# Weight-buffer release and down-projection completion signalling in the expert loop of a hand-synchronised attention + MoE kernel

A Trainium2 kernel in raw Bass, reviewed for correctness before it was run.

## The reference

~~~python
import numpy as np
import jax
import jax.numpy as jnp
def _softmax(x, axis=-1):
    return jax.nn.softmax(x, axis=axis)
def _gelu(x):
    return jax.nn.gelu(x, approximate=True)
def _silu(x):
    return jax.nn.silu(x)
def _sigmoid(x):
    return jax.nn.sigmoid(x)
def _layernorm(x, axis=-1, eps=1e-05):
    m = jnp.mean(x, axis=axis, keepdims=True)
    v = jnp.var(x, axis=axis, keepdims=True)
    return (x - m) / jnp.sqrt(v + eps)
def _scatter_add(tgt, idx, src, axis=0):
    return tgt.at[idx].add(src)
def _segment_sum(src, seg, n):
    return jax.ops.segment_sum(src, seg, n)
kernel_name = 'mk_xattn_ffn_d1_seqx_r4_0881f4'
def setup_inputs(seed: int=0):
    np.random.seed(seed)
    _w = jnp.asarray
    def _rec_inputs():
        import jax
        import jax.numpy as jnp
        _rk = jax.random.key(seed)
        x = 0.5 + 0.2887 * jax.random.normal(jax.random.fold_in(_rk, 1), (4, 512, 512), jnp.float32)
        _lenS = 512 - jax.random.randint(jax.random.fold_in(_rk, 7), (4,), 0, max(1, 512 // 4) + 1, jnp.int32)
        _lenS2 = 512 - jax.random.randint(jax.random.fold_in(_rk, 8), (4,), 0, max(1, 512 // 4) + 1, jnp.int32)
        _ctx_512P = jax.random.normal(jax.random.fold_in(_rk, 11), (4, 16, 128), jnp.float32)
        _ctx_512c = jax.random.dirichlet(jax.random.fold_in(_rk, 511), 0.3 * jnp.ones((16,), jnp.float32), (4, 512))
        _ctx_512t = jnp.einsum('bsk,bkd->bsd', _ctx_512c, _ctx_512P)
        _ctx_512t = _ctx_512t * jax.lax.rsqrt(jnp.mean(jnp.square(_ctx_512t)) + 1e-12) * 0.953939
        ctx_512 = -0.000392918 + 0.999932 * (_ctx_512t + 0.3 * jax.random.normal(jax.random.fold_in(_rk, 611), (4, 512, 128), jnp.float32))
        return (x, ctx_512)
    x, ctx_512 = _rec_inputs()
    def _L0_xattn_setup():
        import jax, jax.numpy as jnp
        import numpy as np
        B, N, D = (16, 512, 128)
        H = 4
        TOP_K_RATIO = 0.3
        key = jax.random.key(seed)
        k1, k2, k3, k4 = jax.random.split(key, 4)
        h = jax.random.normal(k1, (B, N, D), dtype=jnp.float32)
        adj_raw = jax.random.uniform(k2, (B, N, N), dtype=jnp.float32)
        lim = 1.0 / np.sqrt(D)
        Wq = jax.random.uniform(k3, (D, D), minval=-lim, maxval=lim, dtype=jnp.float32)
        Wk = jax.random.uniform(k4, (D, D), minval=-lim, maxval=lim, dtype=jnp.float32)
        gamma_raw = jnp.float32(-0.85)
        return {'h': h, 'adj_raw': adj_raw, 'Wq': Wq, 'Wk': Wk, 'gamma_raw': gamma_raw}
    _L0_xattn_all = _L0_xattn_setup()
    _L0_xattn_in = {k: v for k, v in _L0_xattn_all.items() if k in ('Wq', 'Wk', 'gamma_raw')}
    del _L0_xattn_all
    def _L0_ffn_setup():
        import jax, jax.numpy as jnp
        import numpy as np
        ALPHA = 1.702
        LIMIT = 7.0
        TOP_K = 4
        B, S, H = (1, 256, 512)
        E, D = (16, 512)
        key = jax.random.key(seed)
        ks = jax.random.split(key, 7)
        s = 0.02
        return {'hidden_states': jax.random.normal(ks[0], (B, S, H), dtype=jnp.float32), 'router_weight': jax.random.normal(ks[1], (E, H), dtype=jnp.float32) * s, 'router_bias': jax.random.normal(ks[2], (E,), dtype=jnp.float32) * s, 'gate_up_proj': jax.random.normal(ks[3], (E, H, 2 * D), dtype=jnp.float32) * s, 'gate_up_proj_bias': jax.random.normal(ks[4], (E, 2 * D), dtype=jnp.float32) * s, 'down_proj': jax.random.normal(ks[5], (E, D, H), dtype=jnp.float32) * s, 'down_proj_bias': jax.random.normal(ks[6], (E, H), dtype=jnp.float32) * s}
    _L0_ffn_all = _L0_ffn_setup()
    _L0_ffn_in = {k: v for k, v in _L0_ffn_all.items() if k in ('router_weight', 'router_bias', 'gate_up_proj', 'gate_up_proj_bias', 'down_proj', 'down_proj_bias')}
    del _L0_ffn_all
    return {'x': x, 'ctx_512': ctx_512, 'L0_xattn_Wq': _L0_xattn_in['Wq'], 'L0_xattn_Wk': _L0_xattn_in['Wk'], 'L0_xattn_gamma_raw': _L0_xattn_in['gamma_raw'], 'L0_ffn_router_weight': _L0_ffn_in['router_weight'], 'L0_ffn_router_bias': _L0_ffn_in['router_bias'], 'L0_ffn_gate_up_proj': _L0_ffn_in['gate_up_proj'], 'L0_ffn_gate_up_proj_bias': _L0_ffn_in['gate_up_proj_bias'], 'L0_ffn_down_proj': _L0_ffn_in['down_proj'], 'L0_ffn_down_proj_bias': _L0_ffn_in['down_proj_bias']}
def reference(x, ctx_512, L0_xattn_Wq, L0_xattn_Wk, L0_xattn_gamma_raw, L0_ffn_router_weight, L0_ffn_router_bias, L0_ffn_gate_up_proj, L0_ffn_gate_up_proj_bias, L0_ffn_down_proj, L0_ffn_down_proj_bias):
    import jax
    import jax.numpy as jnp
    def _L0_xattn_ref(h, adj_raw, Wq, Wk, gamma_raw):
        import jax, jax.numpy as jnp
        import numpy as np
        B, N, D = (16, 512, 128)
        H = 4
        TOP_K_RATIO = 0.3
        b, n, dm = h.shape
        d = dm // H
        Q = (h @ Wq.T).reshape(b, n, H, d).transpose(0, 2, 1, 3)
        K = (h @ Wk.T).reshape(b, n, H, d).transpose(0, 2, 1, 3)
        sim = jnp.einsum('bhnd,bhmd->bnm', Q, K) / (jnp.sqrt(jnp.float32(d)) * H)
        k = max(1, int(n * TOP_K_RATIO))
        topk_vals = jax.lax.top_k(sim, k)[0]
        threshold = topk_vals[:, :, -1:]
        sparse_mask = (sim >= threshold).astype(sim.dtype)
        A_learned = jax.nn.sigmoid(sim) * sparse_mask
        A_learned = (A_learned + jnp.swapaxes(A_learned, -1, -2)) * 0.5
        gamma = jax.nn.sigmoid(gamma_raw)
        return (1.0 - gamma) * adj_raw + gamma * A_learned
    def _L0_ffn_ref(hidden_states, router_weight, router_bias, gate_up_proj, gate_up_proj_bias, down_proj, down_proj_bias):
        import jax, jax.numpy as jnp
        import numpy as np
        ALPHA = 1.702
        LIMIT = 7.0
        TOP_K = 4
        B, S, H = (1, 256, 512)
        E, D = (16, 512)
        batch, seq, hdim = hidden_states.shape
        x = hidden_states.reshape(-1, hdim)
        T = x.shape[0]
        logits = x @ router_weight.T + router_bias
        top_val, top_idx = jax.lax.top_k(logits, TOP_K)
        top_val = jax.nn.softmax(top_val, axis=-1)
        router_scores = jnp.zeros_like(logits).at[jnp.arange(T)[:, None], top_idx].set(top_val)
        gate_up = jnp.einsum('th,ehd->etd', x, gate_up_proj) + gate_up_proj_bias[:, None, :]
        gate = gate_up[..., ::2]
        up = gate_up[..., 1::2]
        gate = jnp.minimum(gate, LIMIT)
        up = jnp.clip(up, -LIMIT, LIMIT)
        glu = gate * jax.nn.sigmoid(gate * ALPHA)
        out = jnp.einsum('etd,edh->eth', (up + 1.0) * glu, down_proj) + down_proj_bias[:, None, :]
        out = out * router_scores.T[:, :, None]
        out = out.sum(axis=0)
        return out.reshape(batch, seq, hdim)
    x = x + _L0_xattn_ref(ctx_512, _layernorm(x, axis=-1), L0_xattn_Wq, L0_xattn_Wk, L0_xattn_gamma_raw)
    x = x + _L0_ffn_ref(_layernorm(x, axis=-1), L0_ffn_router_weight, L0_ffn_router_bias, L0_ffn_gate_up_proj, L0_ffn_gate_up_proj_bias, L0_ffn_down_proj, L0_ffn_down_proj_bias)
    return x
_drawn_inputs = setup_inputs
def setup_inputs(seed=0):
    import zlib
    import numpy as np
    out = dict(_drawn_inputs(seed))
    spreads = {}
    factors = {'L0_ffn_router_bias': 6.067,
     'L0_ffn_gate_up_proj_bias': 8.0,
     'L0_ffn_down_proj_bias': 6.205}
    for name, (base, spread) in spreads.items():
        noise = np.random.default_rng([zlib.crc32(name.encode()), seed]).standard_normal(out[name].shape)
        drawn = base * np.exp(spread * noise) if base else spread * noise
        out[name] = jnp.asarray(drawn.astype(out[name].dtype))
    for name, factor in factors.items():
        out[name] = (out[name] * factor).astype(out[name].dtype)
    return out
~~~

## The kernel before

This version failed with a data race:

~~~text
RaceCondition: Single-core race (core 0)
WRITE(wdn) without proper synchronization with prior op READ(wdn) which is PE instruction #412, but this WRITE is only synchronized with PE instructions through #403. The current op is SDMA packets on HWDGE queue of SP (qSPDynamicHW) engines 0,1,2,3,4,5,6,7,8,9,10,11,12,13,14,15 (#29 on engine 0).
Prior Instruction I-2481 :  PE Matmult out=[dt.float32@bank3_set:[[512, 128], [1, 512]]] in=[dt.float32@wdn_set:R[PE_tmp_2479][[4096, 128], [1, 512]], dt.float32@x_sb_set+6656:[[8192, 128], [1, 128]]] start_tensor_calc=True stop_tensor_calc=False tile_size=(128, 128) tile_position=(0, 0) 
Current Instruction I-124 :  SP DMACopy out=[dt.float32@wdn_set:[[4096, 128], [512, 4], [1, 512]], R64[SP_bcreg0_lo:SP_bcreg0_hi]] in=[dt.float32@in_L0_ffn_down_proj_dram_set:R[SP_tmp_122][[512, 128], [65536, 4], [1, 512]], R64[SP_bcreg0_lo:SP_bcreg0_hi]] queue=qSPDynamicHW mode=Copy oob_is_err=True cce_op=AluOpType.bypass single_packet=False ant_dge_precooked=True  update:S[w0_in]+=16
~~~

~~~python
import concourse.bass as bass
from concourse import mybir
from contextlib import ExitStack
P = 128
NB, N, H = 4, 512, 512
C = 128
HEADS = 4
E, TOP_K, D = 16, 4, 512
RT = N // P
NT = NB * RT
TOKENS = NB * N
HC = H // P
KEEP = max(1, int(N * 0.3))
SIM_SCALE = 1.0 / ((C // HEADS) ** 0.5 * HEADS)
ALPHA, LIMIT = 1.702, 7.0
EPS = 1e-5
NEG = -3.0e38
UNROLL = 4
TILES = -(-(TOKENS * TOP_K // P + E - 1) // UNROLL) * UNROLL
SLOTS = E * TOKENS
GU = 2 * D
TABLE = TILES + 2
def xattn_moe_kernel(nc, x, ctx_in, wq, wk, gamma_raw, rw, rb, gup, gupb, dwn, dwnb, out):
    fp32, u32, i32 = mybir.dt.float32, mybir.dt.uint32, mybir.dt.int32
    ALU = mybir.AluOpType
    ACT = mybir.ActivationFunctionType
    AX = mybir.AxisListType
    x_v = x.rearrange("b (r p) h -> p (b r) h", p=P)
    ctx_v = ctx_in.rearrange("b (r p) c -> p (b r) c", p=P)
    out_v = out.rearrange("b n h -> (b n) h")
    gup_v = gup.rearrange("e (c p) d -> e p c d", p=P)
    dwn_v = dwn.rearrange("e (c p) h -> e p c h", p=P)
    xn_d = nc.dram_tensor("xn_rows", [TOKENS + P, H], fp32, kind="Internal").ap()
    acc_d = nc.dram_tensor("acc_rows", [TOKENS + P, H], fp32, kind="Internal").ap()
    slot_d = nc.dram_tensor("slot_rows", [SLOTS + P, 2], u32, kind="Internal").ap()
    ctx = ExitStack()
    with ctx:
        def sb(name, shape, dt=fp32):
            return ctx.enter_context(nc.sbuf_tensor(name, shape, dt))
        def sem(name):
            return ctx.enter_context(nc.semaphore(name))
        banks = [ctx.enter_context(nc.psum_tensor(f"bank{i}", [P, 512], fp32)) for i in range(2)]
        bank67 = [ctx.enter_context(nc.psum_tensor(f"bank{i}", [P, 512], fp32)) for i in range(2, 4)]
        psG = [ctx.enter_context(nc.psum_tensor(f"gate_up_ps{i}", [P, GU], fp32)) for i in range(2)]
        ps_q, ps_k = banks
        ps_s = bank67
        ps_at = psG[0][:, 0:512]
        ps_xt = psG[0][:, 512:1024]
        ps_bd = psG[1][:, 0:512]
        ps_m = psG[1][:, 512:1024]
        ps_logit = ps_m[:, 0:RT * E]
        ps_rank = ps_m[:, 64:64 + RT * E]
        ps_rw = ps_m[:, 128:128 + HC * E]
        ps_scT = ps_m[0:E, 256:256 + P]
        ps_x, ps_h = banks
        ps_y = bank67
        x_sb = sb("x_sb", [P, NT, H])
        ctx_sb = sb("ctx_sb", [P, NT, C])
        wq_sb, wk_sb = sb("wq_sb", [P, C]), sb("wk_sb", [P, C])
        wqT, wkT = sb("wqT", [P, C]), sb("wkT", [P, C])
        rw_sb = sb("rw_sb", [E, H])
        rwT = sb("rwT", [P, HC * E])
        rb_sb = sb("rb_sb", [P, E])
        bd_sb = sb("bd_sb", [E, H])
        ident = sb("ident", [P, P])
        lower = sb("lower", [P, P])
        ones = sb("ones", [P, P])
        iota_e = sb("iota_e", [P, E])
        slot0_e = sb("slot0_e", [P, E])
        token_id = sb("token_id", [P, NT], i32)
        pad_i = sb("pad_i", [P, (SLOTS + P) // P], i32)
        pad_rows = sb("pad_rows", [P, (SLOTS + P) // P, 2], i32)
        zero_rows = sb("zero_rows", [P, H])
        gam = sb("gam", [P, 4])
        eps_c = sb("eps_c", [P, 1])
        ctxT, qT, kT = sb("ctxT", [P, N]), sb("qT", [P, N]), sb("kT", [P, N])
        sim = sb("sim", [P, 2, RT, N])
        work = sb("work", [P, N])
        top8 = sb("top8", [P, 8])
        thr = sb("thr", [P, RT])
        A = sb("A", [P, RT, N])
        base = sb("base", [P, RT, N])
        x1 = sb("x1", [P, RT, N])
        xn2 = sb("xn2", [P, RT, N])
        xn2T = sb("xn2T", [P, RT, N])
        st = sb("st", [P, RT, 6])
        mv = sb("mv", [P, RT, 2])
        sd = sb("sd", [P, RT])
        rs = sb("rs", [P, RT])
        s1, b1 = sb("s1", [P, RT]), sb("b1", [P, RT])
        r2, b2 = sb("r2", [P, RT]), sb("b2", [P, RT])
        logit = sb("logit", [P, RT, E])
        best = sb("best", [P, RT, 8])
        best_i = sb("best_i", [P, RT, 8], u32)
        ek = sb("ek", [P, RT, TOP_K])
        dl = sb("dl", [P, RT, TOP_K])
        ex = sb("ex", [P, RT, TOP_K])
        den = sb("den", [P, RT])
        score = sb("score", [P, RT, TOP_K])
        hot = sb("hot", [P, RT, TOP_K, E])
        hotv = sb("hotv", [P, RT, TOP_K, E])
        onehot = sb("onehot", [P, RT, E])
        before = sb("before", [P, NT + 1, E])
        dense = sb("dense", [P, RT, E])
        denseT = sb("denseT", [E, P])
        pos = sb("pos", [P, RT, E])
        posk = sb("posk", [P, RT, TOP_K])
        slot_i = sb("slot_i", [P, NT * TOP_K], u32)
        payload = sb("payload", [P, NT * TOP_K, 2], u32)
        base_out = sb("base_out", [P, RT, N])
        cnt = sb("cnt", [1, E])
        ncmp = sb("ncmp", [1, E, E])
        jtab = sb("jtab", [1, E])
        til = sb("til", [1, E])
        cum = sb("cum", [1, 2, E])
        ttab = sb("ttab", [1, TABLE])
        alt = sb("alt", [1, E])
        cmp_t = sb("cmp_t", [1, TABLE, E])
        cmp_w = sb("cmp_w", [1, TABLE, E])
        tf = sb("tf", [1, 6, TABLE])
        tile_tab = sb("tile_tab", [1, 4, TABLE], i32)
        end_tab = sb("end_tab", [1, E], i32)
        wgu = sb("wgu", [P, 2, HC, GU])
        wdn = sb("wdn", [P, 2, HC, H])
        bgu = sb("bgu", [P, 2, GU])
        slot_sb = sb("slot_sb", [P, UNROLL, 2], u32)
        xg = x_sb[:, 0:2, :]
        xT = x_sb[:, 2:4, :]
        gu = x_sb[:, 4:6, :].rearrange("p a h -> p (a h)")
        gc = x_sb[:, 6, :]
        uc = x_sb[:, 7, :]
        sg = x_sb[:, 8, :]
        h1 = x_sb[:, 9, :]
        hb = x_sb[:, 10:12, :]
        hT = x_sb[:, 12:14, :]
        yb = x_sb[:, 14:16, :]
        S = {}
        for name in ("const_in", "ctx_in_s", "bias_in", "pad_out", "pool_c", "dve_c", "wT_ps", "wT_done", "gam_done",
                     "ctxT_ps", "ctxT_done", "q_ps", "k_ps", "qk_done", "s_ps", "s_done", "sig_done",
                     "a_done", "at_ps", "x1_done", "var1", "sd1", "aff1", "base_done", "var2", "sd2", "aff2",
                     "xn2_done", "xn2_out", "xt_ps", "xt_done", "logit_ps", "dl_done", "ex_done", "hot_done",
                     "rank_ps", "dense_done", "scT_ps", "scT_done", "bd_ps", "bo_done", "acc_out", "slots_done",
                     "payload_done", "scat", "chain", "cnt_ps", "table_done",
                     "w0_in", "w1_in", "gathered0", "gathered1", "xT_ps", "xT_done", "gu_ps", "gu_read", "gc_done", "sg_done",
                     "h_done", "hT_ps", "hT_done", "y_ps", "y_done", "added", "down_done",
                     "fin", "achain", "pchain"):
            S[name] = sem(name)
        x_in = [sem(f"x_in{b}") for b in range(NB)]
        slots_in = [sem(f"slots_in{k}") for k in range(UNROLL)]
        block = ctx.enter_context(nc.Block())
        @block.sync
        def _(sp):
            sp.dma_start(ctx_sb[:], ctx_v).then_inc(S["ctx_in_s"], 16)
            sp.dma_start(wq_sb[:], wq).then_inc(S["const_in"], 16)
            sp.dma_start(wk_sb[:], wk).then_inc(S["const_in"], 16)
            sp.dma_start(rw_sb[:], rw).then_inc(S["const_in"], 16)
            sp.dma_start(bd_sb[:], dwnb).then_inc(S["const_in"], 16)
            sp.dma_start(rb_sb[:], rb.rearrange("(a e) -> a e", a=1).broadcast_to([P, E])).then_inc(S["const_in"], 16)
            sp.dma_start(gam[:, 0:1], gamma_raw.rearrange("(a e) -> a e", a=1).broadcast_to([P, 1])).then_inc(S["const_in"], 16)
            for b in range(NB):
                sp.dma_start(x_sb[:, b * RT:(b + 1) * RT, :], x_v[:, b * RT:(b + 1) * RT, :]).then_inc(x_in[b], 16)
            sp.wait_ge(S["dve_c"], 3)
            sp.dma_start(slot_d.rearrange("(p a) t -> p a t", p=P), pad_rows[:].bitcast(u32)).then_inc(S["pad_out"], 16)
            sp.dma_start(xn_d[TOKENS:TOKENS + P, :], zero_rows[:]).then_inc(S["pad_out"], 16)
            sp.dma_start(acc_d[TOKENS:TOKENS + P, :], zero_rows[:]).then_inc(S["pad_out"], 16)
            def load_expert(e, par):
                done = S["w1_in"] if par else S["w0_in"]
                sp.dma_start(wgu[:, par], gup_v[e]).then_inc(done, 16)
                sp.dma_start(wdn[:, par], dwn_v[e]).then_inc(done, 16)
                sp.dma_start(bgu[:, par], gupb[e:e + 1, :].broadcast_to([P, GU])).then_inc(done, 16)
            load_expert(0, 0)
            load_expert(1, 1)
            for b in range(NB):
                rows = slice(b * N, (b + 1) * N)
                sp.wait_ge(S["xn2_done"], RT * (b + 1))
                sp.dma_start(xn_d[rows, :].rearrange("(r p) h -> p r h", p=P), xn2[:]).then_inc(S["xn2_out"], 16)
                sp.wait_ge(S["bo_done"], RT * (b + 1))
                sp.dma_start(acc_d[rows, :].rearrange("(r p) h -> p r h", p=P), base_out[:]).then_inc(S["acc_out"], 16)
            sp.wait_ge(S["table_done"], 1)
            with sp.Fori(1, E // 2) as i:
                for par in range(2):
                    end = sp.value_load(end_tab[0:1, bass.ds(2 * i + (par - 2), 1)], min_val=0, max_val=TILES)
                    sp.wait_ge(S["down_done"], end + 1)
                    e = 2 * i + par
                    done = S["w1_in"] if par else S["w0_in"]
                    sp.dma_start(wgu[:, par], gup_v[bass.ds(e, 1)].rearrange("a p c d -> p (a c) d")).then_inc(done, 16)
                    sp.dma_start(wdn[:, par], dwn_v[bass.ds(e, 1)].rearrange("a p c d -> p (a c) d")).then_inc(done, 16)
                    sp.dma_start(bgu[:, par], gupb[bass.ds(e, 1), :].broadcast_to([P, GU])).then_inc(done, 16)
            sp.wait_ge(S["added"], 16 * TILES)
            sp.dma_start(out_v, acc_d[0:TOKENS, :]).then_inc(S["fin"], 16)
            sp.wait_ge(S["fin"], 16)
        @block.gpsimd
        def _(pool):
            c = S["pool_c"]
            pool.memset(ident[:], 0.0).then_inc(c, 1)
            pool.memset(lower[:], 1.0).then_inc(c, 1)
            pool.memset(ones[:], 1.0).then_inc(c, 1)
            pool.wait_ge(c, 3)
            pool.affine_select(out=ident[:], in_=ident[:], compare_op=ALU.not_equal, fill=1.0, base=0,
                               pattern=[[-1, P]], channel_multiplier=1).then_inc(c, 1)
            pool.affine_select(out=lower[:], in_=lower[:], compare_op=ALU.is_gt, fill=0.0, base=0,
                               pattern=[[1, P]], channel_multiplier=-1).then_inc(c, 1)
            kw = dict(allow_small_or_imprecise_dtypes=True)
            pool.iota(iota_e[:], pattern=[[1, E]], base=0, channel_multiplier=0, **kw).then_inc(c, 1)
            pool.iota(slot0_e[:], pattern=[[TOKENS, E]], base=0, channel_multiplier=0, **kw).then_inc(c, 1)
            pool.iota(token_id[:], pattern=[[P, NT]], base=0, channel_multiplier=1).then_inc(c, 1)
            pool.iota(pad_i[:], pattern=[[1, (SLOTS + P) // P]], base=0, channel_multiplier=1).then_inc(c, 1)
            pool.iota(jtab[:], pattern=[[P, E]], base=0, channel_multiplier=0, **kw).then_inc(c, 1)
            pool.iota(ttab[:], pattern=[[1, TABLE]], base=0, channel_multiplier=0, **kw).then_inc(c, 1)
            pool.memset(alt[:], -1.0).then_inc(c, 1)
            pool.wait_ge(c, 12)
            pool.memset(alt[:, 0:E:2], 1.0).then_inc(c, 1)
            pool.wait_ge(S["pad_out"], 48)
            for b in range(NB):
                pool.wait_ge(S["payload_done"], b + 1)
                for k in range(b * RT * TOP_K, (b + 1) * RT * TOP_K):
                    pool.indirect_dma_start(slot_d, bass.IndirectOffsetOnAxis(slot_i[:, k:k + 1], 0),
                                            payload[:, k, :], None).then_inc(S["scat"], 16)
            pool.wait_ge(S["scat"], 16 * NT * TOP_K)
            pool.sem_inc(S["slots_done"], 1)
            pool.wait_ge(S["xn2_out"], 16 * NB)
            pool.wait_ge(S["acc_out"], 16 * NB)
            def gather(T, k):
                gathered = S[f"gathered{k % 2}"]
                pool.indirect_dma_start(xg[:, k % 2, :], None, xn_d,
                                        bass.IndirectOffsetOnAxis(slot_sb[:, k, 0:1], 0)).then_inc(gathered, 16)
            def add(T, k):
                pool.indirect_dma_start(acc_d, bass.IndirectOffsetOnAxis(slot_sb[:, k, 0:1], 0),
                                        yb[:, k % 2, :], None, compute_op=ALU.add).then_inc(S["added"], 16)
            def step(T, k, first=False, last=False):
                nk, pk = (k + 1) % UNROLL, (k - 1) % UNROLL
                if not last:
                    pool.wait_ge(slots_in[nk], 16 * ((T + 1 - nk) // UNROLL + 1) if isinstance(T, int) else 4 * (T + 1 - nk) + 16)
                    if not first:
                        pool.wait_ge(S["xT_ps"], T)
                    pool.sem_inc(S["pchain"], 1)
                    gather(T + 1, nk)
                if not first:
                    pool.wait_ge(S["y_done"], T)
                    if not (isinstance(T, int) and T == 1):
                        pool.wait_ge(S["added"], 16 * (T - 1))
                    pool.sem_inc(S["pchain"], 1)
                    add(T - 1, pk)
            pool.wait_ge(slots_in[0], 16)
            gather(0, 0)
            for T in range(UNROLL):
                step(T, T, first=(T == 0))
            with pool.Fori(1, TILES // UNROLL) as lap:
                for k in range(UNROLL - 1):
                    step(UNROLL * lap + k, k)
                k = UNROLL - 1
                T = UNROLL * lap + k
                step(T, k)
            pool.wait_ge(S["y_done"], TILES)
            pool.wait_ge(S["added"], 16 * (TILES - 1))
            add(TILES - 1, UNROLL - 1)
            pool.wait_ge(S["gathered0"], 16 * (TILES // 2 + 1))
        @block.scalar
        def _(act):
            n = [0]
            def link(ins):
                n[0] += 1
                ins.then_inc(S["achain"], 1)
                act.wait_ge(S["achain"], n[0])
            act.wait_ge(S["const_in"], 96)
            nc.scalar.activation(gam[:, 1:2], gam[:, 0:1], ACT.Sigmoid).then_inc(S["gam_done"], 1)
            def front(b):
                act.wait_ge(S["ctxT_ps"], b + 1)
                if b:
                    act.wait_ge(S["k_ps"], b)
                nc.scalar.copy(ctxT[:], ps_q[:]).then_inc(S["ctxT_done"], 1)
                if b:
                    act.wait_ge(S["s_ps"], RT * b)
                act.wait_ge(S["q_ps"], b + 1)
                nc.scalar.copy(qT[:], ps_q[:]).then_inc(S["qk_done"], 1)
                act.wait_ge(S["k_ps"], b + 1)
                nc.scalar.copy(kT[:], ps_k[:]).then_inc(S["qk_done"], 1)
                for r in range(RT):
                    i = RT * b + r
                    act.wait_ge(S["s_ps"], i + 1)
                    if b >= 2:
                        act.wait_ge(S["a_done"], RT * (b - 1))
                    nc.scalar.copy(sim[:, b % 2, r, :], ps_s[i % 2][:]).then_inc(S["s_done"], 1)
            front(0)
            for b in range(NB):
                if b + 1 < NB:
                    front(b + 1)
                if b:
                    act.wait_ge(S["x1_done"], RT * b)
                    act.wait_ge(S["at_ps"], RT * b)
                act.wait_ge(S["s_done"], RT * (b + 1))
                for r in range(RT):
                    nc.scalar.activation(A[:, r, :], sim[:, b % 2, r, :], ACT.Sigmoid, scale=SIM_SCALE).then_inc(S["sig_done"], 1)
                act.wait_ge(S["var1"], b + 1)
                nc.scalar.activation(sd[:], mv[:, :, 1], ACT.Sqrt, bias=eps_c[:]).then_inc(S["sd1"], 1)
                act.wait_ge(S["aff1"], b + 1)
                for r in range(RT):
                    nc.scalar.activation(base[:, r, :], x_sb[:, RT * b + r, :], ACT.Identity,
                                         bias=b1[:, r:r + 1], scale=s1[:, r:r + 1]).then_inc(S["base_done"], 1)
                act.wait_ge(S["var2"], b + 1)
                nc.scalar.activation(sd[:], mv[:, :, 1], ACT.Sqrt, bias=eps_c[:]).then_inc(S["sd2"], 1)
                act.wait_ge(S["aff2"], b + 1)
                if b:
                    act.wait_ge(S["xn2_out"], 16 * b)
                    act.wait_ge(S["xt_ps"], RT * b)
                for r in range(RT):
                    nc.scalar.activation(xn2[:, r, :], x1[:, r, :], ACT.Identity,
                                         bias=b2[:, r:r + 1], scale=r2[:, r:r + 1]).then_inc(S["xn2_done"], 1)
                if b:
                    act.wait_ge(S["logit_ps"], b)
                for r in range(RT):
                    act.wait_ge(S["xt_ps"], RT * b + r + 1)
                    nc.scalar.copy(xn2T[:, r, :], ps_xt).then_inc(S["xt_done"], 1)
                act.wait_ge(S["dl_done"], b + 1)
                nc.scalar.activation(ex[:], dl[:], ACT.Exp).then_inc(S["ex_done"], 1)
                for r in range(RT):
                    i = RT * b + r
                    act.wait_ge(S["scT_ps"], i + 1)
                    if i:
                        act.wait_ge(S["bd_ps"], i)
                    nc.scalar.copy(denseT[:], ps_scT).then_inc(S["scT_done"], 1)
            act.wait_ge(S["table_done"], 1)
            act.wait_ge(S["slots_done"], 1)
            def load_slots(T, k):
                off = act.value_load(tile_tab[0:1, 0, T:T + 1] if isinstance(T, int) else tile_tab[0:1, 0, bass.ds(T, 1)],
                                     min_val=0, max_val=SLOTS)
                act.dma_start(slot_sb[:, k, :], slot_d[bass.ds(off, P), :]).then_inc(slots_in[k], 16)
            def copy_xT(T, k):
                act.wait_ge(S["xT_ps"], T + 1)
                if not (isinstance(T, int) and T < 2):
                    act.wait_ge(S["gu_ps"], T - 1)
                nc.scalar.copy(xT[:, k % 2, :], ps_x[:]).then_inc(S["xT_done"], 1)
            def sigmoid(T, k):
                act.wait_ge(S["gc_done"], T + 1)
                if not (isinstance(T, int) and T == 0):
                    act.wait_ge(S["h_done"], T)
                nc.scalar.activation(sg, gc, ACT.Sigmoid, scale=ALPHA).then_inc(S["sg_done"], 1)
            def copy_hT(T, k):
                act.wait_ge(S["hT_ps"], T + 1)
                if not (isinstance(T, int) and T < 2):
                    act.wait_ge(S["down_done"], T)
                nc.scalar.copy(hT[:, k % 2, :], ps_h[:]).then_inc(S["hT_done"], 1)
            def scale_y(T, k):
                act.wait_ge(S["y_ps"], T + 1)
                if not (isinstance(T, int) and T < 2):
                    act.wait_ge(S["added"], 16 * (T - 1))
                nc.scalar.mul(yb[:, k % 2, :], ps_y[k % 2][:],
                              slot_sb[:, k, 1:2].bitcast(fp32)).then_inc(S["y_done"], 1)
            def step(T, k):
                know = isinstance(T, int)
                if not (know and T == 0):
                    copy_hT(T - 1, (k - 1) % UNROLL)
                copy_xT(T + 1, (k + 1) % UNROLL)
                sigmoid(T, k)
                if not (know and T < 2):
                    act.wait_ge(S["added"], 16 * (T - 1))
                load_slots(T + 2, (k + 2) % UNROLL)
                if not (know and T == 0):
                    scale_y(T - 1, (k - 1) % UNROLL)
            load_slots(0, 0)
            load_slots(1, 1)
            copy_xT(0, 0)
            for T in range(UNROLL):
                step(T, T)
            with act.Fori(1, TILES // UNROLL) as lap:
                for k in range(UNROLL):
                    step(UNROLL * lap + k, k)
            copy_hT(TILES - 1, UNROLL - 1)
            scale_y(TILES - 1, UNROLL - 1)
        @block.tensor
        def _(pe):
            T_ = nc.tensor.transpose
            pe.wait_ge(S["pool_c"], 5)
            pe.wait_ge(S["const_in"], 96)
            T_(ps_k[:, 0:P], wq_sb[:], ident[:])
            T_(ps_k[:, P:2 * P], wk_sb[:], ident[:])
            for c in range(HC):
                last = T_(ps_rw[:, c * E:(c + 1) * E], rw_sb[:, c * P:(c + 1) * P], ident[0:E, 0:E])
            last.then_inc(S["wT_ps"], 1)
            pe.wait_ge(S["ctx_in_s"], 16)
            def front(b):
                if b:
                    pe.wait_ge(S["qk_done"], 2 * b)
                for r in range(RT):
                    last = T_(ps_q[:, r * P:(r + 1) * P], ctx_sb[:, b * RT + r, :], ident[:])
                last.then_inc(S["ctxT_ps"], 1)
                pe.wait_ge(S["ctxT_done"], b + 1)
                if b == 0:
                    pe.wait_ge(S["wT_done"], 3)
                nc.tensor.matmul(ps_q[:], wqT[:], ctxT[:], start=True, stop=True).then_inc(S["q_ps"], 1)
                nc.tensor.matmul(ps_k[:], wkT[:], ctxT[:], start=True, stop=True).then_inc(S["k_ps"], 1)
                pe.wait_ge(S["qk_done"], 2 * b + 2)
                for r in range(RT):
                    i = RT * b + r
                    if i >= 2:
                        pe.wait_ge(S["s_done"], i - 1)
                    nc.tensor.matmul(ps_s[i % 2][:], qT[:, r * P:(r + 1) * P], kT[:], start=True, stop=True).then_inc(S["s_ps"], 1)
            front(0)
            for b in range(NB):
                if b + 1 < NB:
                    front(b + 1)
                pe.wait_ge(S["a_done"], RT * (b + 1))
                for r in range(RT):
                    i = RT * b + r
                    if i:
                        pe.wait_ge(S["x1_done"], i)
                    for j in range(RT):
                        last = T_(ps_at[:, j * P:(j + 1) * P], A[:, j, r * P:(r + 1) * P], ident[:])
                    last.then_inc(S["at_ps"], 1)
                for r in range(RT):
                    i = RT * b + r
                    pe.wait_ge(S["xn2_done"], i + 1)
                    if i:
                        pe.wait_ge(S["xt_done"], i)
                    for c in range(HC):
                        last = T_(ps_xt[:, c * P:(c + 1) * P], xn2[:, r, c * P:(c + 1) * P], ident[:])
                    last.then_inc(S["xt_ps"], 1)
                if b:
                    pe.wait_ge(S["payload_done"], b)
                pe.wait_ge(S["xt_done"], RT * (b + 1))
                for r in range(RT):
                    for c in range(HC):
                        last = nc.tensor.matmul(ps_logit[:, r * E:(r + 1) * E], xn2T[:, r, c * P:(c + 1) * P],
                                                rwT[:, c * E:(c + 1) * E], start=(c == 0), stop=(c == HC - 1))
                last.then_inc(S["logit_ps"], 1)
                pe.wait_ge(S["hot_done"], b + 1)
                nc.tensor.matmul(ps_rank, lower[:], onehot[:].rearrange("p r e -> p (r e)"), start=True, stop=False)
                nc.tensor.matmul(ps_rank, ones[:], before[:, b * RT:(b + 1) * RT, :].rearrange("p r e -> p (r e)"),
                                 start=False, stop=True).then_inc(S["rank_ps"], 1)
                pe.wait_ge(S["dense_done"], b + 1)
                pe.wait_ge(S["payload_done"], b + 1)
                for r in range(RT):
                    i = RT * b + r
                    if i:
                        pe.wait_ge(S["scT_done"], i)
                    T_(ps_scT, dense[:, r, :], ident[:]).then_inc(S["scT_ps"], 1)
                    pe.wait_ge(S["scT_done"], i + 1)
                    if i:
                        pe.wait_ge(S["bo_done"], i)
                    nc.tensor.matmul(ps_bd, denseT[:], bd_sb[:], start=True, stop=True).then_inc(S["bd_ps"], 1)
            nc.tensor.matmul(ps_rank[:, 0:E], ones[:], before[:, NT, :], start=True, stop=True).then_inc(S["cnt_ps"], 1)
            pe.wait_ge(S["table_done"], 1)
            pe.sem_inc(S["down_done"], 1)
            pe.wait_ge(S["bo_done"], NT)
            def tr_x(T, k):
                pe.wait_ge(S[f"gathered{k % 2}"], 8 * (T - k % 2) + 16)
                if not (isinstance(T, int) and T == 0):
                    pe.wait_ge(S["xT_done"], T)
                for c in range(HC):
                    last = T_(ps_x[:, c * P:(c + 1) * P], xg[:, k % 2, c * P:(c + 1) * P], ident[:])
                last.then_inc(S["xT_ps"], 1)
            def tr_h(T, k):
                pe.wait_ge(S["h_done"], T + 1)
                if not (isinstance(T, int) and T == 0):
                    pe.wait_ge(S["hT_done"], T)
                for c in range(HC):
                    last = T_(ps_h[:, c * P:(c + 1) * P], hb[:, k % 2, c * P:(c + 1) * P], ident[:])
                last.then_inc(S["hT_ps"], 1)
            def tab(row, T, hi):
                return pe.value_load(tile_tab[0:1, row, T:T + 1] if isinstance(T, int) else tile_tab[0:1, row, bass.ds(T, 1)],
                                     min_val=0, max_val=hi)
            def gate_up(T, k, half, buf):
                for c in range(HC):
                    last = nc.tensor.matmul(psG[k % 2][:, half * 512:(half + 1) * 512], xT[:, k % 2, c * P:(c + 1) * P],
                                            wgu[:, bass.ds(buf, 1), c, half * 512:(half + 1) * 512].rearrange("p a d -> p (a d)"),
                                            start=(c == 0), stop=(c == HC - 1))
                if half:
                    last.then_inc(S["gu_ps"], 1)
            def down(T, k, buf):
                pe.wait_ge(S["hT_done"], T + 1)
                if not (isinstance(T, int) and T < 2):
                    pe.wait_ge(S["y_done"], T - 1)
                for c in range(HC):
                    last = nc.tensor.matmul(ps_y[k % 2][:], hT[:, k % 2, c * P:(c + 1) * P],
                                            wdn[:, bass.ds(buf, 1), c, :].rearrange("p a d -> p (a d)"),
                                            start=(c == 0), stop=(c == HC - 1))
                last.then_inc(S["y_ps"], 1)
                pe.sem_inc(S["down_done"], 1)
            def step(T, k):
                know = isinstance(T, int)
                buf, even, odd = tab(1, T, 1), tab(2, T, 48 * 8), tab(3, T, 48 * 8)
                pe.wait_ge(S["w0_in"], even)
                pe.wait_ge(S["w1_in"], odd)
                pe.wait_ge(S["xT_done"], T + 1)
                if not (know and T < 2):
                    pe.wait_ge(S["gu_read"], T - 1)
                gate_up(T, k, 0, buf)
                if not (know and T == 0):
                    tr_h(T - 1, (k - 1) % UNROLL)
                tr_x(T + 1, (k + 1) % UNROLL)
                gate_up(T, k, 1, buf)
                if not (know and T == 0):
                    down(T - 1, (k - 1) % UNROLL, tab(1, T - 1, 1))
            tr_x(0, 0)
            for T in range(UNROLL):
                step(T, T)
            with pe.Fori(1, TILES // UNROLL) as lap:
                for k in range(UNROLL):
                    step(UNROLL * lap + k, k)
            tr_h(TILES - 1, UNROLL - 1)
            down(TILES - 1, UNROLL - 1, tab(1, TILES - 1, 1))
        @block.vector
        def _(dve):
            n = [0]
            V = nc.vector
            def link(ins):
                n[0] += 1
                ins.then_inc(S["chain"], 1)
                dve.wait_ge(S["chain"], n[0])
            dve.wait_ge(S["pool_c"], 13)
            link(V.memset(pad_rows[:], 0))
            V.memset(zero_rows[:], 0.0).then_inc(S["dve_c"], 1)
            V.memset(eps_c[:], EPS).then_inc(S["dve_c"], 1)
            V.tensor_scalar(pad_rows[:, :, 0], pad_i[:], P - 1, TOKENS, ALU.bitwise_and, ALU.bitwise_or).then_inc(S["dve_c"], 1)
            V.memset(before[:, 0, :], 0.0).then_inc(S["dve_c"], 1)
            V.tensor_copy(payload[:, :, 0].rearrange("p (i k) -> p i k", k=TOP_K),
                          token_id[:].bitcast(u32).unsqueeze(2).broadcast_to([P, NT, TOP_K])).then_inc(S["dve_c"], 1)
            dve.wait_ge(S["wT_ps"], 1)
            V.tensor_copy(wqT[:], ps_k[:, 0:P]).then_inc(S["wT_done"], 1)
            V.tensor_copy(wkT[:], ps_k[:, P:2 * P]).then_inc(S["wT_done"], 1)
            V.tensor_copy(rwT[:], ps_rw).then_inc(S["wT_done"], 1)
            dve.wait_ge(S["gam_done"], 1)
            link(V.tensor_scalar(gam[:, 2:3], gam[:, 1:2], 0.5, None, ALU.mult))
            link(V.tensor_scalar(gam[:, 3:4], gam[:, 1:2], -1.0, 1.0, ALU.mult, ALU.add))
            for b in range(NB):
                dve.wait_ge(x_in[b], 16)
                for r in range(RT):
                    link(V.bn_stats(st[:, r, :], x_sb[:, b * RT + r, :]))
                for r in range(RT):
                    ins = V.bn_aggr(mv[:, r, :], st[:, r, :])
                    if r < RT - 1:
                        link(ins)
                ins.then_inc(S["var1"], 1)
                dve.wait_ge(S["sd1"], b + 1)
                link(V.reciprocal(rs[:], sd[:]))
                link(V.tensor_scalar(rs[:], rs[:], gam[:, 3:4], None, ALU.mult))
                link(V.tensor_tensor(b1[:], mv[:, :, 0], rs[:], ALU.mult))
                link(V.tensor_scalar(b1[:], b1[:], -1.0, None, ALU.mult))
                V.tensor_scalar(s1[:], rs[:], 1.0, None, ALU.add).then_inc(S["aff1"], 1)
                for r in range(RT):
                    dve.wait_ge(S["s_done"], RT * b + r + 1)
                    src = sim[:, b % 2, r, :]
                    for q in range((KEEP - 1) // 8):
                        link(V.max(top8[:], src if q == 0 else work[:]))
                        link(V.match_replace(work[:], top8[:], src if q == 0 else work[:], NEG))
                    link(V.max(top8[:], work[:]))
                    link(V.tensor_copy(thr[:, r:r + 1], top8[:, (KEEP - 1) % 8:(KEEP - 1) % 8 + 1]))
                dve.wait_ge(S["sig_done"], RT * (b + 1))
                for r in range(RT):
                    V.scalar_tensor_tensor(out=A[:, r, :], in0=sim[:, b % 2, r, :], scalar=thr[:, r:r + 1],
                                           in1=A[:, r, :], op0=ALU.is_ge, op1=ALU.mult).then_inc(S["a_done"], 1)
                dve.wait_ge(S["a_done"], RT * (b + 1))
                dve.wait_ge(S["base_done"], RT * (b + 1))
                for r in range(RT):
                    link(V.scalar_tensor_tensor(out=base[:, r, :], in0=A[:, r, :], scalar=gam[:, 2:3],
                                                in1=base[:, r, :], op0=ALU.mult, op1=ALU.add))
                if b:
                    dve.wait_ge(S["xn2_done"], RT * b)
                for r in range(RT):
                    dve.wait_ge(S["at_ps"], RT * b + r + 1)
                    V.scalar_tensor_tensor(out=x1[:, r, :], in0=ps_at, scalar=gam[:, 2:3],
                                           in1=base[:, r, :], op0=ALU.mult, op1=ALU.add).then_inc(S["x1_done"], 1)
                dve.wait_ge(S["x1_done"], RT * (b + 1))
                for r in range(RT):
                    link(V.bn_stats(st[:, r, :], x1[:, r, :]))
                for r in range(RT):
                    ins = V.bn_aggr(mv[:, r, :], st[:, r, :])
                    if r < RT - 1:
                        link(ins)
                ins.then_inc(S["var2"], 1)
                dve.wait_ge(S["sd2"], b + 1)
                link(V.reciprocal(r2[:], sd[:]))
                link(V.tensor_tensor(b2[:], mv[:, :, 0], r2[:], ALU.mult))
                V.tensor_scalar(b2[:], b2[:], -1.0, None, ALU.mult).then_inc(S["aff2"], 1)
                dve.wait_ge(S["logit_ps"], b + 1)
                link(V.tensor_tensor(logit[:], ps_logit.rearrange("p (r e) -> p r e", e=E),
                                     rb_sb[:].unsqueeze(1).broadcast_to([P, RT, E]), ALU.add))
                for r in range(RT):
                    link(V.max(best[:, r, :], logit[:, r, :]))
                    link(V.max_index(best_i[:, r, :], best[:, r, :], logit[:, r, :]))
                V.tensor_tensor(dl[:], best[:, :, 0:TOP_K], best[:, :, 0:1].broadcast_to([P, RT, TOP_K]),
                                ALU.subtract).then_inc(S["dl_done"], 1)
                link(V.tensor_copy(ek[:], best_i[:, :, 0:TOP_K]))
                link(V.tensor_tensor(hot[:].rearrange("p r k e -> p (r k) e"),
                                     iota_e[:].unsqueeze(1).broadcast_to([P, RT * TOP_K, E]),
                                     ek[:].rearrange("p r k -> p (r k)").unsqueeze(2).broadcast_to([P, RT * TOP_K, E]),
                                     ALU.is_equal))
                link(V.tensor_reduce(onehot[:], hot[:].rearrange("p r k e -> p r e k"), AX.X, ALU.add))
                for r in range(RT):
                    i = RT * b + r
                    ins = V.tensor_tensor(before[:, i + 1, :], before[:, i, :], onehot[:, r, :], ALU.add)
                    if r < RT - 1:
                        link(ins)
                ins.then_inc(S["hot_done"], 1)
                dve.wait_ge(S["ex_done"], b + 1)
                link(V.tensor_reduce(den[:], ex[:], AX.X, ALU.add))
                link(V.reciprocal(den[:], den[:]))
                link(V.tensor_tensor(score[:], ex[:], den[:].unsqueeze(2).broadcast_to([P, RT, TOP_K]), ALU.mult))
                link(V.tensor_tensor(hotv[:].rearrange("p r k e -> p (r k) e"), hot[:].rearrange("p r k e -> p (r k) e"),
                                     score[:].rearrange("p r k -> p (r k)").unsqueeze(2).broadcast_to([P, RT * TOP_K, E]),
                                     ALU.mult))
                V.tensor_reduce(dense[:], hotv[:].rearrange("p r k e -> p r e k"), AX.X, ALU.add).then_inc(S["dense_done"], 1)
                dve.wait_ge(S["dense_done"], b + 1)
                dve.wait_ge(S["rank_ps"], b + 1)
                link(V.tensor_tensor(pos[:], ps_rank.rearrange("p (r e) -> p r e", e=E),
                                     slot0_e[:].unsqueeze(1).broadcast_to([P, RT, E]), ALU.add))
                for r in range(RT):
                    link(V.tensor_tensor(hotv[:, r], hot[:, r], pos[:, r, :].unsqueeze(1).broadcast_to([P, TOP_K, E]), ALU.mult))
                link(V.tensor_reduce(posk[:], hotv[:], AX.X, ALU.add))
                sl = slice(b * RT * TOP_K, (b + 1) * RT * TOP_K)
                link(V.tensor_copy(slot_i[:, sl], posk[:].rearrange("p r k -> p (r k)")))
                V.tensor_copy(payload[:, sl, 1].bitcast(fp32), score[:].rearrange("p r k -> p (r k)")).then_inc(S["payload_done"], 1)
                if b:
                    dve.wait_ge(S["acc_out"], 16 * b)
                for r in range(RT):
                    i = RT * b + r
                    dve.wait_ge(S["bd_ps"], i + 1)
                    V.tensor_tensor(base_out[:, r, :], ps_bd, x1[:, r, :], ALU.add).then_inc(S["bo_done"], 1)
            dve.wait_ge(S["cnt_ps"], 1)
            link(V.tensor_copy(cnt[:], ps_rank[0:1, 0:E]))
            link(V.tensor_tensor(ncmp[:], cnt[:].unsqueeze(2).broadcast_to([1, E, E]),
                                 jtab[:].unsqueeze(1).broadcast_to([1, E, E]), ALU.is_gt))
            link(V.tensor_reduce(til[:], ncmp[:], AX.X, ALU.add))
            link(V.tensor_copy(cum[:, 0, :], til[:]))
            src = 0
            for s in (1, 2, 4, 8):
                link(V.tensor_tensor(cum[:, 1 - src, s:E], cum[:, src, s:E], cum[:, src, 0:E - s], ALU.add))
                link(V.tensor_copy(cum[:, 1 - src, 0:s], cum[:, src, 0:s]))
                src = 1 - src
            link(V.tensor_copy(end_tab[:], cum[:, src, :]))
            link(V.tensor_tensor(cmp_t[:], ttab[:].unsqueeze(2).broadcast_to([1, TABLE, E]),
                                 cum[:, src, :].unsqueeze(1).broadcast_to([1, TABLE, E]), ALU.is_ge))
            link(V.tensor_reduce(tf[:, 0, :], cmp_t[:], AX.X, ALU.add))
            link(V.tensor_tensor(cmp_w[:], cmp_t[:], til[:].unsqueeze(1).broadcast_to([1, TABLE, E]), ALU.mult))
            link(V.tensor_reduce(tf[:, 1, :], cmp_w[:], AX.X, ALU.add))
            link(V.tensor_tensor(cmp_w[:], cmp_t[:], alt[:].unsqueeze(1).broadcast_to([1, TABLE, E]), ALU.mult))
            link(V.tensor_reduce(tf[:, 2, :], cmp_w[:], AX.X, ALU.add))
            link(V.tensor_tensor(tf[:, 3, :], ttab[:], tf[:, 1, :], ALU.subtract))
            link(V.tensor_scalar(tf[:, 3, :], tf[:, 3, :], float(P), None, ALU.mult))
            link(V.scalar_tensor_tensor(out=tf[:, 3, :], in0=tf[:, 0, :], scalar=float(TOKENS), in1=tf[:, 3, :],
                                        op0=ALU.mult, op1=ALU.add))
            link(V.tensor_scalar(tf[:, 3, :], tf[:, 3, :], float(SLOTS), None, ALU.min))
            link(V.tensor_scalar(tf[:, 0, :], tf[:, 0, :], float(E - 1), None, ALU.min))
            link(V.tensor_tensor(tf[:, 4, :], tf[:, 0, :], tf[:, 2, :], ALU.subtract))
            link(V.tensor_scalar(tf[:, 4, :], tf[:, 4, :], 2.0, 24.0, ALU.add, ALU.mult))
            link(V.tensor_scalar(tf[:, 4, :], tf[:, 4, :], float(48 * E // 2), None, ALU.min))
            link(V.tensor_tensor(tf[:, 5, :], tf[:, 0, :], tf[:, 2, :], ALU.add))
            link(V.tensor_scalar(tf[:, 5, :], tf[:, 5, :], 24.0, 48.0, ALU.mult, ALU.max))
            link(V.tensor_copy(tile_tab[:, 0, :], tf[:, 3, :]))
            link(V.tensor_copy(tile_tab[:, 1, :], tf[:, 2, :]))
            link(V.tensor_copy(tile_tab[:, 2, :], tf[:, 4, :]))
            V.tensor_copy(tile_tab[:, 3, :], tf[:, 5, :]).then_inc(S["table_done"], 1)
            dve.wait_ge(S["table_done"], 1)
            c0 = n[0]
            def step(T, k):
                know = isinstance(T, int)
                buf = dve.value_load(tile_tab[0:1, 1, T:T + 1] if know else tile_tab[0:1, 1, bass.ds(T, 1)],
                                     min_val=0, max_val=1)
                dve.wait_ge(S["gu_ps"], T + 1)
                V.tensor_tensor(gu, psG[k % 2][:], bgu[:, bass.ds(buf, 1), :].rearrange("p a d -> p (a d)"),
                                ALU.add).then_inc(S["gu_read"], 1)
                dve.wait_ge(S["gu_read"], T + 1)
                gv = gu.rearrange("p (d t) -> p t d", t=2)
                V.tensor_scalar(gc, gv[:, 0, :], LIMIT, None, ALU.min).then_inc(S["gc_done"], 1)
                V.tensor_scalar(uc, gv[:, 1, :], LIMIT, -LIMIT, ALU.min, ALU.max).then_inc(S["chain"], 1)
                dve.wait_ge(S["chain"], 2 * T + (c0 + 1))
                dve.wait_ge(S["gc_done"], T + 1)
                V.scalar_tensor_tensor(out=h1, in0=uc, scalar=1.0, in1=gc, op0=ALU.add, op1=ALU.mult).then_inc(S["chain"], 1)
                dve.wait_ge(S["chain"], 2 * T + (c0 + 2))
                dve.wait_ge(S["sg_done"], T + 1)
                if not (know and T < 2):
                    dve.wait_ge(S["hT_ps"], T - 1)
                V.tensor_tensor(hb[:, k % 2, :], h1, sg, ALU.mult).then_inc(S["h_done"], 1)
            for T in range(UNROLL):
                step(T, T)
            with dve.Fori(1, TILES // UNROLL) as lap:
                for k in range(UNROLL):
                    step(UNROLL * lap + k, k)
_INS = ["x", "ctx_512", "L0_xattn_Wq", "L0_xattn_Wk", "L0_xattn_gamma_raw", "L0_ffn_router_weight",
        "L0_ffn_router_bias", "L0_ffn_gate_up_proj", "L0_ffn_gate_up_proj_bias", "L0_ffn_down_proj",
        "L0_ffn_down_proj_bias"]
_OUTS = [((4, 512, 512), "float32")]
def kernel(**inputs):
    import numpy as _np
    import concourse.bacc as _bacc
    from concourse import mybir as _mybir
    from concourse.bass_utils import run_bass_kernel_spmd as _run
    nc = _bacc.Bacc("TRN2", target_bir_lowering=False, num_devices=1)
    arrays, args = {}, []
    for name in _INS:
        a = _np.ascontiguousarray(_np.atleast_1d(_np.asarray(inputs[name])))
        arrays[f"in_{name}_dram"] = a
        args.append(nc.dram_tensor(f"in_{name}_dram", a.shape, _mybir.dt.from_np(a.dtype), kind="ExternalInput").ap())
    for i, (shape, dtype) in enumerate(_OUTS):
        dt = _mybir.dt.from_np(_np.dtype(dtype))
        args.append(nc.dram_tensor(f"out_{i}_dram", shape, dt, kind="ExternalOutput").ap())
    xattn_moe_kernel(nc, *args)
    r = _run(nc, [arrays], core_ids=[0])
    return r.results[0]["out_0_dram"]
~~~

## The change

The kernel streams expert weights through two SBUF buffers while PE runs 80 token tiles. The change drops the separate `down_done` counter, which a standalone PE increment advanced, and lets `y_ps`, raised by the last down-projection matmul itself, release the buffers. One increment before the first tile biases `y_ps` by one, so SP waits for `end + 1`, the `hT` reuse wait stays at `T`, and the wait before scaling becomes `T + 2`.

~~~diff
--- before.py
+++ after.py
@@ -141,9 +141,9 @@
                      "xn2_done", "xn2_out", "xt_ps", "xt_done", "logit_ps", "dl_done", "ex_done", "hot_done",
                      "rank_ps", "dense_done", "scT_ps", "scT_done", "bd_ps", "bo_done", "acc_out", "slots_done",
                      "payload_done", "scat", "chain", "cnt_ps", "table_done",
                      "w0_in", "w1_in", "gathered0", "gathered1", "xT_ps", "xT_done", "gu_ps", "gu_read", "gc_done", "sg_done",
-                     "h_done", "hT_ps", "hT_done", "y_ps", "y_done", "added", "down_done",
+                     "h_done", "hT_ps", "hT_done", "y_ps", "y_done", "added",
                      "fin", "achain", "pchain"):
             S[name] = sem(name)
         x_in = [sem(f"x_in{b}") for b in range(NB)]
         slots_in = [sem(f"slots_in{k}") for k in range(UNROLL)]
@@ -179,9 +179,9 @@
             sp.wait_ge(S["table_done"], 1)
             with sp.Fori(1, E // 2) as i:
                 for par in range(2):
                     end = sp.value_load(end_tab[0:1, bass.ds(2 * i + (par - 2), 1)], min_val=0, max_val=TILES)
-                    sp.wait_ge(S["down_done"], end + 1)
+                    sp.wait_ge(S["y_ps"], end + 1)
                     e = 2 * i + par
                     done = S["w1_in"] if par else S["w0_in"]
                     sp.dma_start(wgu[:, par], gup_v[bass.ds(e, 1)].rearrange("a p c d -> p (a c) d")).then_inc(done, 16)
                     sp.dma_start(wdn[:, par], dwn_v[bass.ds(e, 1)].rearrange("a p c d -> p (a c) d")).then_inc(done, 16)
@@ -337,12 +337,12 @@
                 nc.scalar.activation(sg, gc, ACT.Sigmoid, scale=ALPHA).then_inc(S["sg_done"], 1)
             def copy_hT(T, k):
                 act.wait_ge(S["hT_ps"], T + 1)
                 if not (isinstance(T, int) and T < 2):
-                    act.wait_ge(S["down_done"], T)
+                    act.wait_ge(S["y_ps"], T)
                 nc.scalar.copy(hT[:, k % 2, :], ps_h[:]).then_inc(S["hT_done"], 1)
             def scale_y(T, k):
-                act.wait_ge(S["y_ps"], T + 1)
+                act.wait_ge(S["y_ps"], T + 2)
                 if not (isinstance(T, int) and T < 2):
                     act.wait_ge(S["added"], 16 * (T - 1))
                 nc.scalar.mul(yb[:, k % 2, :], ps_y[k % 2][:],
                               slot_sb[:, k, 1:2].bitcast(fp32)).then_inc(S["y_done"], 1)
@@ -439,9 +439,9 @@
                         pe.wait_ge(S["bo_done"], i)
                     nc.tensor.matmul(ps_bd, denseT[:], bd_sb[:], start=True, stop=True).then_inc(S["bd_ps"], 1)
             nc.tensor.matmul(ps_rank[:, 0:E], ones[:], before[:, NT, :], start=True, stop=True).then_inc(S["cnt_ps"], 1)
             pe.wait_ge(S["table_done"], 1)
-            pe.sem_inc(S["down_done"], 1)
+            pe.sem_inc(S["y_ps"], 1)
             pe.wait_ge(S["bo_done"], NT)
             def tr_x(T, k):
                 pe.wait_ge(S[f"gathered{k % 2}"], 8 * (T - k % 2) + 16)
                 if not (isinstance(T, int) and T == 0):
@@ -474,9 +474,8 @@
                     last = nc.tensor.matmul(ps_y[k % 2][:], hT[:, k % 2, c * P:(c + 1) * P],
                                             wdn[:, bass.ds(buf, 1), c, :].rearrange("p a d -> p (a d)"),
                                             start=(c == 0), stop=(c == HC - 1))
                 last.then_inc(S["y_ps"], 1)
-                pe.sem_inc(S["down_done"], 1)
             def step(T, k):
                 know = isinstance(T, int)
                 buf, even, odd = tab(1, T, 1), tab(2, T, 48 * 8), tab(3, T, 48 * 8)
                 pe.wait_ge(S["w0_in"], even)
~~~

## The check

The check is the build for the chip, then a run in the instruction-level simulator with its race detector on. The run must end, and the outputs must be finite and agree with the reference within bounds. The ways it can end:

A. it passes
B. a data race: two accesses to the same memory (SBUF, PSUM or DRAM) that nothing orders, a PSUM bank conflict among them
C. a semaphore race: a wait that different increments can meet, or an increment or clear that is not ordered with a wait and can change what the wait sees
D. deadlock or hang: instructions wait on each other for ever, whether the build finds the cycle, the simulator stops, or the run times out
E. NaN or inf turns up in an output or on the way
F. wrong values: finite, but they differ from the reference by more than the check allows
G. a read of memory that was never written or still holds another tile's data, or an access out of bounds
H. the build refuses the kernel: no space, an operand or instruction that the hardware rules do not allow, or a check of the builder such as low-precision accumulation
I. the chip stops the program with an error

## The review, before the run

**Release of `wgu`, `wdn`, `bgu` (was the race).** The old `pe.sem_inc(S["down_done"], 1)` ran on the sequencer and did not imply that the matmul before it had finished. The Trainium skill's PSUM page says to attach the increment to the producing instruction, and `last.then_inc(S["y_ps"], 1)` does so.
- In the reported failure, #412 is the first matmul of `down(5)`: 295 + 20·T instructions at the end of step T puts `down(5)` at #412–415. Expert 0 therefore has `end` = 6.
- SP now needs `y_ps` ≥ 7, which is the bias plus downs 0..5, so #415 is covered.
- `gate_up(5)` is earlier on PE, so `wgu` is covered.
- `bgu` is read by DVE before `h_done`, then `hT_ps`, `hT_done` and the down matmul, so it is covered transitively.
- The `wgu` DMA in the failing run was not flagged against `gate_up(6)` reading the other buffer. Register-indexed slices are evidently compared by their real addresses.

**Every use of `y_ps`.** The total is 1 + 80 = 81.
- `scale_y(T)` waits `T + 2`, meaning downs 0..T. For T = 79 that is 81, which is reached.
- `copy_hT(T)` waits `T`, meaning downs 0..T-2, the previous user of `hT[:, k % 2]`.
- SP's largest wait is `end_tab[13] + 1`, at most 81.
- No `down_done` use remains. All increments come from PE in order, the bias first.

**Deadlock.**
- `down(end-1)` runs in step `end`, a tile of expert e-1, which does not wait for expert e's load. This needs every expert to own at least one tile.
- The mean count is 512. Bias spread (about 0.12) against logit spread (about 0.45) moves counts by some 180, so an empty expert is very unlikely. An empty expert would deadlock or let one load overwrite another.
- ACT step T needs `gather(T+1)`, which pool issues before waiting `y_done` ≥ T. No cycle.

**Weight semaphores.**
- For real tiles, `even` and `odd` are multiples of 48 and never ask for a future expert, except that expert 0's tiles have `odd` = 48 and so ask for expert 1's load, which SP issues up front. Load e is issued only after PE consumed load e-2, so increments of successive loads are ordered.
- The least trusted place is the padding tiles. There `tf[:, 0]` clamps to 15 while parity is 0, so `odd` = (15 + 0)·24 = 360, inside expert 15's 336→384.
- PE already waited for 384 on expert 15's tiles, so nothing is ambiguous in fact. Only a detector that ignores what the waiter already knows would object.

**Other buffers.**
- `slot_sb[k]`: `load_slots(T+2)` waits `added` ≥ 16(T-1), so `add(T-2)` and `scale_y(T-2)` are done.
- `yb`: `scale_y(T)` waits for `add(T-2)`. Adds are serial, one in flight.
- `xg`: `gather(T+1)` waits for `tr_x(T-1)`. Parity semaphores keep one gather per counter.
- `psG`: `gu_read` ≥ T-1. `ps_y`: `y_done` ≥ T-1. `ps_x` and `ps_h`: `xT_done` and `hT_done`.
- The attention phase and tiles up to about 6 ran under the detector in the earlier version.
- `load_slots(81)` is never waited for, but it is in bounds (`TABLE` = 82) and nothing else touches its slot.

**Values.**
- KEEP = 153: 19 rounds remove 152 values, and index 0 of the next `max` is the threshold.
- `s1`/`b1`, γ/2 on A and its transpose, gate/up interleave, clamps and (up+1)·glu match the reference.
- Pad row ids are `(p + a) & 127 | 2048`, and row p·257 + a is congruent to p + a mod 128, so destinations within a tile are unique. Padding scores are 0 and `xn_d` pad rows are zero.
- Matmuls are fp32. Top-k flips should be rare.

**Build.** The change adds no instruction kind and frees one semaphore.

Chances: A 0.77, B 0.05, C 0.07, D 0.03, E 0.01, F 0.04, G 0.01, H 0.01, I 0.01.

Forecast: A

## The result

The version failed with a semaphore race.

~~~text
SemaphoreRace: The program ends on core 0 but no engine of the core is ordered after these semaphore increments. Wait for each on core 0 before the program ends (a plain Pool drain also waits for Pool's own DMAs):
  semaphore $172 slots_in1: Activation (I-1052) (incremented it to 336)
~~~

## The repair

A later version passed the same check. Against the failing version:

~~~diff
--- before.py
+++ after.py
@@ -255,6 +255,7 @@
             pool.wait_ge(S["added"], 16 * (TILES - 1))
             add(TILES - 1, UNROLL - 1)
             pool.wait_ge(S["gathered0"], 16 * (TILES // 2 + 1))
+            pool.wait_ge(slots_in[1], 16 * (TILES // UNROLL + 1))
         @block.scalar
         def _(act):
             n = [0]
~~~

## Why

The fault is in lines the change did not touch. ACT issues slot loads two tiles ahead, and Pool consumes them only one tile ahead, so one load at the end has no consumer.

**The issuing side.** ACT calls `load_slots(0, 0)` and `load_slots(1, 1)`. Each `step(T, k)` then runs `load_slots(T + 2, (k + 2) % UNROLL)`, also in the last steps. `TILES` is 64 + 15 = 79, rounded up to 80, so T runs 0..79 and the loads are numbered 0..81. Each adds 16 to `slots_in[k]`, with k the load number mod 4:
- `slots_in[0]`: loads 0, 4, ..., 80, which is 21 loads, final value 336.
- `slots_in[1]`: loads 1, 5, ..., 81, which is 21 loads, final value 336.
- `slots_in[2]` and `slots_in[3]`: 20 loads each, final value 320.

**The waiting side.** The only waits on these semaphores are in Pool. One is `pool.wait_ge(slots_in[0], 16)` before the first gather. The other is in `step`, for load T + 1, with value `4 * (T + 1 - nk) + 16` inside the loop. `last` is never passed as true, so step 79 still waits for load 80.
- `slots_in[0]`: load 80 asks for 4·80 + 16 = 336, the final value.
- `slots_in[1]`: the last wait is for load 77, 4·76 + 16 = 320, which is 16 short.
- `slots_in[2]`: load 78 asks for 320. `slots_in[3]`: load 79 asks for 320. Both are final.

Load 81 is therefore the only slot load without a wait. It takes `slots_in[1]` from 320 to 336, which is the message: `semaphore $172 slots_in1: Activation (I-1052) (incremented it to 336)`.

Nothing else orders the end of the program after it. ACT goes on to `copy_hT` and `scale_y` for the last tile, but later work on the issuing engine does not wait for a DMA that engine started. SP's last waits, on `added` and `fin`, count other DMAs.

**Why it appears only now.** The earlier version has the same loads and waits, but it was stopped by the `wdn` race. This run reports no such race and is judged at program end. The later version keeps every `y_ps` edit and passes, so those edits removed the earlier fault and have nothing to do with this one.

**The repair.** The added line is `pool.wait_ge(slots_in[1], 16 * (TILES // UNROLL + 1))`, which is 16·21 = 336. It makes Pool's end wait for load 81, so the load has landed before the program ends. That is a real ordering and cures the reported condition. It adds no cycle: ACT's load 81 waits for `added` ≥ 16·78, meaning adds 0..77, which Pool issues earlier in its own stream.

The surplus load itself remains, as does the surplus load 80 with its gather. Not issuing load 81 at all, by peeling the last ACT step, would also remove the cause (not run).

The failing run does not show whether its outputs had already been compared. The later pass does show that the values agree once this one wait is added.

## On a chip

The output of this run should not suffer, because no code reads the slot data of load 81. A DMA may still be writing `slot_sb` and raising `slots_in1` when the program ends, and the Trainium skill's DMA page says that a DMA semaphore must be 0 at its first use, so a late increment could upset later work. No chip run is shown, and SP still waits for the remaining adds and the output copy after this load is issued, so in practice it would probably have landed by then.

## The review in hindsight

The review found the very instruction and dismissed it: "`load_slots(81)` is never waited for, but it is in bounds (`TABLE` = 82) and nothing else touches its slot." It judged the load as a memory access only. It assumed without checking that a DMA whose data nobody uses needs no wait, and did not ask what its increment means at program end.

It counted the final value of `y_ps` (81) against the waits but did not do the same for the four `slots_in` semaphores. That count gives 336 raised against 320 awaited on `slots_in[1]`. The code also held a hint: Pool's `pool.wait_ge(S["gathered0"], 16 * (TILES // 2 + 1))` is a closing wait whose count of 41 includes the surplus gather 80. The surplus slot load has no such line.

The 0.07 given to C had the right letter beside the wrong place. It named the padding tiles' `odd` = 360 as least trusted. Those lines are unchanged in the version that passed.

The reading of the `y_ps` change was right: no `wdn` race was reported again, and the later version passes with those edits in place.

## What to carry to other kernels

Where a loop prefetches ahead of its consumer, compare the final value of each DMA semaphore with the largest value any engine waits for, slot by slot. A surplus load at the tail that ACT or SP issues needs a closing wait even when its data is never read, if no engine is otherwise ordered after its increment, because later work on the issuing engine does not wait for the DMA. After a change removes one race, recheck the untouched tail of the program too, since the earlier failure may have stopped the run before a fault there could show.
